# A change to a kernel

A Trainium2 kernel in Tile for eight cores. Each change is traced through the code before it is run; then its result is given, and at the end why.

## The inputs

From the reference program:

~~~python
kernel_name = 'mk_adaln_d1_jaxref_r8_846b46'
_drawn_inputs = setup_float32
def setup_float32(seed: int=0):
    np.random.seed(seed)
    _w = jnp.asarray
    def _L0_attn_setup():
        import jax, jax.numpy as jnp
        import numpy as np
        N_FILTERS = 128
        N_HEADS = 16
        key = jax.random.key(0)
        k1, k2, k3 = jax.random.split(key, 3)
        x = jax.random.normal(k1, (8, 128, N_FILTERS), dtype=jnp.float32)
        w_qkv = jax.random.normal(k2, (N_FILTERS, N_FILTERS * 3), dtype=jnp.float32) * (0.02 / N_FILTERS) ** 0.5
        w_out = jax.random.normal(k3, (N_FILTERS, N_FILTERS), dtype=jnp.float32) * (0.02 / N_FILTERS) ** 0.5
        return {'x': x, 'w_qkv': w_qkv, 'w_out': w_out}
    _L0_attn_in = _L0_attn_setup()
    def _L0_ffn_setup():
        import jax, jax.numpy as jnp
        import numpy as np
        TOP_K = 2
        EPS = 1e-20
        def _moe(x, w_router, w_gate, w_up, w_down):
            B, S, D = x.shape
            E = w_router.shape[1]
            xf = x.reshape(-1, D)
            T = xf.shape[0]
            scores = jax.nn.softmax(xf @ w_router, axis=-1)
            topk_w, topk_idx = jax.lax.top_k(scores, TOP_K)
            topk_w = topk_w / (jnp.sum(topk_w, axis=-1, keepdims=True) + EPS)
            comb = jnp.zeros((T, E), dtype=xf.dtype).at[jnp.arange(T)[:, None], topk_idx].set(topk_w)
            g = jnp.einsum('td,edh->eth', xf, w_gate)
            u = jnp.einsum('td,edh->eth', xf, w_up)
            h = jax.nn.silu(g) * u
            out_e = jnp.einsum('eth,ehd->etd', h, w_down)
            y = jnp.einsum('etd,te->td', out_e, comb)
            return y.reshape(B, S, D)
        key = jax.random.key(0)
        ks = jax.random.split(key, 5)
        B, S, D, E, H = (2, 256, 128, 8, 176)
        sd = 1.0 / np.sqrt(D)
        sh = 1.0 / np.sqrt(H)
        return {'x': jax.random.normal(ks[0], (B, S, D), dtype=jnp.float32), 'w_router': jax.random.normal(ks[1], (D, E), dtype=jnp.float32) * sd, 'w_gate': jax.random.normal(ks[2], (E, D, H), dtype=jnp.float32) * sd, 'w_up': jax.random.normal(ks[3], (E, D, H), dtype=jnp.float32) * sd, 'w_down': jax.random.normal(ks[4], (E, H, D), dtype=jnp.float32) * sh}
    _L0_ffn_in = _L0_ffn_setup()
    _L0_c = _w((lambda *s: np.random.randn(*s).astype(np.float32) * 0.05)(8, 128))
    _L0_wmod = _w((lambda *s: np.random.randn(*s).astype(np.float32) * 0.05)(128, 6 * 128) * 128 ** (-0.5))
    _d = {'L0_attn_x': _L0_attn_in['x'], 'L0_attn_w_qkv': _L0_attn_in['w_qkv'], 'L0_attn_w_out': _L0_attn_in['w_out'], 'L0_ffn_w_router': _L0_ffn_in['w_router'], 'L0_ffn_w_gate': _L0_ffn_in['w_gate'], 'L0_ffn_w_up': _L0_ffn_in['w_up'], 'L0_ffn_w_down': _L0_ffn_in['w_down'], 'L0_c': _L0_c, 'L0_wmod': _L0_wmod}
    _x0 = _d['L0_attn_x']
    _d['L0_attn_x'] = jax.random.normal(jax.random.fold_in(jax.random.key(0), 1), (8, 512, 128), dtype=_x0.dtype)
    del _x0
    return _d
def setup_float32(seed=0):
    import zlib
    import numpy as np
    out = dict(_drawn_inputs(seed))
    spreads = {}
    factors = {'L0_attn_w_qkv': 22.25, 'L0_attn_w_out': 22.821}
    for name, (base, spread) in spreads.items():
        noise = np.random.default_rng([zlib.crc32(name.encode()), seed]).standard_normal(out[name].shape)
        drawn = base * np.exp(spread * noise) if base else spread * noise
        out[name] = jnp.asarray(drawn.astype(out[name].dtype))
    for name, factor in factors.items():
        out[name] = (out[name] * factor).astype(out[name].dtype)
    return out
def setup_inputs():
    return {k: jnp.asarray(v).astype(jnp.bfloat16) for k, v in setup_float32(0).items()}
~~~

## The kernel

This version passes the check below.

~~~python
from contextlib import ExitStack
import concourse.bass as bass
from concourse import mybir
from concourse.kernels.custom_comms.operand import get_peer_info
from concourse.libnrt import PhysicalAddress, logical_to_physical_core_id
F32 = mybir.dt.float32
BF16 = mybir.dt.bfloat16
ACT = mybir.ActivationFunctionType
OP = mybir.AluOpType
PSUM = bass.MemoryType.PSUM
N = 512
D = 128
H = 16
E = 8
HID = 176
NJ = E * HID // 128
EPS = 1e-5
SCALE = 128.0 ** -0.5
LIMIT = (60.0 / SCALE) ** 2
def input_shard_spec():
    mesh = ("core_a", "core_b", "hbm")
    return {"L0_attn_x": (mesh, None, None), "L0_c": (mesh, None)}
def pieces():
    out = []
    for j in range(NJ):
        lo, hi = j * 128, (j + 1) * 128
        for e in range(lo // HID, (hi - 1) // HID + 1):
            a, b = max(lo, e * HID), min(hi, (e + 1) * HID)
            out.append((j, e, a - lo, b - lo, a - e * HID, b - e * HID))
    return out
CHUNKS = ((0, 0, 128), (1, 0, 128), (2, 0, 128), (3, 0, 128))
SHIPS = ((0, 3), (3, 4))
HOP = {("PE", "PE"): 0.02, ("PE", "DVE"): 0.21, ("PE", "ACT"): 0.21, ("DVE", "PE"): 0.19, ("DVE", "DVE"): 0.13,
       ("DVE", "ACT"): 0.15, ("DVE", "POOL"): 0.14, ("ACT", "PE"): 0.2, ("ACT", "DVE"): 0.12, ("ACT", "ACT"): 0.2,
       ("ACT", "POOL"): 0.15, ("POOL", "DVE"): 0.12, ("POOL", "PE"): 0.2, ("POOL", "ACT"): 0.15, ("POOL", "POOL"): 0.1}
class Op:
    def __init__(self, eng, dur, deps, emit, prio, takes=False):
        self.eng, self.dur, self.deps, self.emit, self.prio, self.takes = eng, dur, deps, emit, prio, takes
        self.start = self.end = None
        self.freed_by = None
def order_ops(ops, slots):
    free = dict.fromkeys(("PE", "ACT", "DVE", "POOL"), 0.0)
    left, taken, done = list(ops), [], []
    def ready(op):
        deps = op.deps
        if op.takes and len(taken) >= slots:
            deps = deps + [taken[-slots].freed_by]
        if any(d.end is None for d in deps):
            return None
        return max([0.0] + [d.end + HOP[d.eng, op.eng] for d in deps])
    while left:
        best = {}
        for op in left:
            r = ready(op)
            if r is None:
                continue
            best.setdefault(op.eng, []).append((max(r, free[op.eng]), op))
        picks = []
        for eng, cands in best.items():
            t0 = min(t for t, _ in cands)
            picks.append(min(((t, op) for t, op in cands if t <= t0 + 0.03), key=lambda c: (c[1].prio, c[0])))
        t, op = min(picks, key=lambda c: c[0])
        op.start, op.end = t, t + op.dur
        free[op.eng] = op.end
        if op.takes:
            taken.append(op)
        left.remove(op)
        done.append(op)
    return done
def kernel(tc, ins, outs):
    nc = tc.nc
    x_d, c_d = ins["L0_attn_x"], ins["L0_c"]
    out = outs[0]
    with ExitStack() as st:
        cp = st.enter_context(tc.tile_pool(name="const", bufs=1))
        wk = st.enter_context(tc.tile_pool(name="work", bufs=2))
        pp = st.enter_context(tc.tile_pool(name="probs", bufs=3))
        ps_s = st.enter_context(tc.tile_pool(name="ps_s", bufs=2, space=PSUM))
        ps_av = st.enter_context(tc.tile_pool(name="ps_av", bufs=1, space=PSUM))
        ps_m = st.enter_context(tc.tile_pool(name="ps_m", bufs=3, space=PSUM))
        xs = cp.tile([128, 4, D], BF16, name="xs")
        nc.sync.dma_start(out=xs[:], in_=x_d[0].rearrange("(p j) d -> p j d", p=128))
        cT = cp.tile([128, 1], BF16, name="cT")
        nc.scalar.dma_start(out=cT[:], in_=c_d[:, :].rearrange("o k -> k o"))
        x2 = cp.tile([64, D], BF16, name="x2")
        wmod = cp.tile([128, 6 * D], BF16, name="wmod")
        nc.scalar.dma_start(out=wmod[:], in_=ins["L0_wmod"][:, :])
        wqkv = cp.tile([128, 3 * D], BF16, name="wqkv")
        nc.sync.dma_start(out=wqkv[:], in_=ins["L0_attn_w_qkv"][:, :])
        wo = cp.tile([128, D], BF16, name="wo")
        nc.sync.dma_start(out=wo[:], in_=ins["L0_attn_w_out"][:, :])
        wr = cp.tile([128, E], BF16, name="wr")
        nc.sync.dma_start(out=wr[:], in_=ins["L0_ffn_w_router"][:, :])
        wg = cp.tile([128, E, HID], BF16, name="wg")
        nc.sync.dma_start(out=wg[:], in_=ins["L0_ffn_w_gate"].rearrange("e d h -> d e h"))
        wu = cp.tile([128, E, HID], BF16, name="wu")
        nc.sync.dma_start(out=wu[:], in_=ins["L0_ffn_w_up"].rearrange("e d h -> d e h"))
        wd = cp.tile([128, NJ, D], BF16, name="wd")
        nc.sync.dma_start(
            out=wd[:],
            in_=ins["L0_ffn_w_down"].rearrange("e h d -> (e h) d").rearrange("(j p) d -> p j d", p=128),
        )
        ET = mybir.EngineType
        st.enter_context(tc.manual_schedule(engines={ET.PE, ET.Activation, ET.DVE, ET.Pool}))
        nc.sync.dma_start(out=x2[:], in_=x_d[0].rearrange("(p j) d -> p j d", p=128)[64:128, 3, :])
        junk = cp.tile([128, 512], BF16, name="junk")
        nc.vector.memset(junk[:], 0.0)
        ident = cp.tile([128, 128], BF16, name="ident")
        nc.gpsimd.memset(ident[:], 1.0)
        nc.gpsimd.affine_select(out=ident[:], in_=ident[:], pattern=[[-1, 128]], compare_op=OP.is_equal,
                                fill=0.0, base=0, channel_multiplier=1)
        nhalf = cp.tile([128, 4], F32, name="nhalf")
        nc.gpsimd.memset(nhalf[:], -0.5)
        mask = cp.tile([128, 8], F32, name="mask")
        nc.gpsimd.memset(mask[:], 1.0)
        nc.gpsimd.affine_select(out=mask[:], in_=mask[:], pattern=[[-8, 8]], compare_op=OP.is_ge,
                                fill=0.0, base=0, channel_multiplier=1)
        nc.gpsimd.affine_select(out=mask[:], in_=mask[:], pattern=[[8, 8]], compare_op=OP.is_ge,
                                fill=0.0, base=7, channel_multiplier=-1)
        ind = cp.tile([128, 8], F32, name="ind")
        nc.gpsimd.memset(ind[:], 1.0)
        nc.gpsimd.affine_select(out=ind[:], in_=ind[:], pattern=[[-1, 8]], compare_op=OP.is_equal,
                                fill=0.0, base=-64, channel_multiplier=1)
        blk = cp.tile([64, 32], BF16, name="blk")
        nc.gpsimd.memset(blk[:], 0.0)
        nc.gpsimd.tensor_copy(out=blk[:, 0:8], in_=mask[0:64, :])
        P = pieces()
        qT = cp.tile([128, 2, N], BF16, name="qT")
        nc.vector.memset(qT[64:128], 0.0)
        kT = cp.tile([128, 2, N], BF16, name="kT")
        nc.vector.memset(kT[64:128], 0.0)
        wuz = cp.tile([128, len(P), 128], BF16, name="wuz")
        nc.vector.memset(wuz[:], 0.0)
        vt = cp.tile([128, 4, H, 9], BF16, name="vt")
        tc_ = cp.tile([128, 1], F32, name="tc_")
        nc.scalar.activation(out=tc_[:], in_=cT[:], func=ACT.Tanh, scale=0.5)
        ch = cp.tile([128, 1], F32, name="ch")
        nc.gpsimd.tensor_scalar(out=ch[:], in0=cT[:], scalar1=0.5, scalar2=None, op0=OP.mult)
        s1 = cp.tile([128, 128], BF16, name="s1")
        nc.scalar.activation(out=s1[:], in_=tc_[:].to_broadcast([128, 128]), func=ACT.Identity, scale=ch[:], bias=ch[:])
        warm = ps_s.tile([128, 512], F32, tag="s", name="warm")
        for i in range(7):
            nc.tensor.matmul(warm[:], lhsT=junk[:, 0:128], rhs=junk[:], start=True, stop=True)
        pmod = ps_m.tile([128, 512], F32, tag="m", name="pmod")
        for j in range(6):
            nc.tensor.matmul(pmod[:, j:j + 1], lhsT=wmod[:, j * D:(j + 1) * D], rhs=s1[:, 0:1], start=True, stop=True)
        for i, j in enumerate((2, 5)):
            nc.tensor.matmul(pmod[:, 128 * (i + 1):128 * (i + 2)], lhsT=s1[:], rhs=wmod[:, j * D:(j + 1) * D],
                             start=True, stop=True)
        for i in range(3):
            nc.tensor.matmul(warm[:], lhsT=junk[:, 0:128], rhs=junk[:], start=True, stop=True)
        st1 = cp.tile([128, 4, 6], F32, name="st1")
        mv1 = cp.tile([128, 4, 2], F32, name="mv1")
        ve1 = cp.tile([128, 4], F32, name="ve1")
        rs1 = cp.tile([128, 4], F32, name="rs1")
        for u in range(2):
            for t in (2 * u, 2 * u + 1):
                nc.vector.bn_stats(out=st1[:, t, :], in_=xs[:, t, :])
            for t in (2 * u, 2 * u + 1):
                nc.vector.bn_aggr(out=mv1[:, t, :], in_=st1[:, t, :])
            sl = slice(2 * u, 2 * u + 2)
            nc.vector.tensor_scalar(out=ve1[:, sl], in0=mv1[:, sl, 1], scalar1=EPS, scalar2=None, op0=OP.add)
            nc.gpsimd.tensor_tensor(out=rs1[:, sl], in0=ve1[:, sl], in1=nhalf[:, sl], op=OP.pow)
        xn = cp.tile([128, 4, D], BF16, name="xn1")
        ptr = ps_m.tile([128, 512], BF16, tag="m", name="ptr")
        modT = cp.tile([128, 6], F32, name="modT")
        m1 = cp.tile([128, 6], F32, name="m1")
        for t in range(4):
            if t == 2:
                nc.vector.tensor_copy(out=modT[:], in_=pmod[:, 0:6])
                nc.vector.tensor_scalar(out=m1[:], in0=modT[:], scalar1=1.0, scalar2=None, op0=OP.add)
            nc.vector.tensor_scalar(out=xn[:, t, :], in0=xs[:, t, :], scalar1=mv1[:, t, 0:1], scalar2=rs1[:, t:t + 1],
                                    op0=OP.subtract, op1=OP.mult)
            nc.tensor.transpose(ptr[:, t * 128:(t + 1) * 128], xn[:, t, :], ident[:])
        pm = cp.tile([128, 256], F32, name="pm")
        nc.scalar.copy(out=pm[:], in_=pmod[:, 128:384])
        hT = cp.tile([128, N], BF16, name="hT")
        nc.scalar.activation(out=hT[:, 0:256], in_=ptr[:, 0:256], func=ACT.Identity, scale=m1[:, 1:2],
                             bias=modT[:, 0:1])
        nc.vector.tensor_scalar(out=hT[:, 256:512], in0=ptr[:, 256:512], scalar1=m1[:, 1:2], scalar2=modT[:, 0:1],
                                op0=OP.mult, op1=OP.add)
        km = cp.tile([128, H, N], BF16, name="km")
        def mask_k(h):
            nc.vector.tensor_scalar(out=km[:, h, :], in0=kT[:, h // 8, :], scalar1=mask[:, h % 8:h % 8 + 1],
                                    scalar2=ind[:, h % 8:h % 8 + 1], op0=OP.mult, op1=OP.add)
        def project_qk(base, hf, name):
            t = ps_m.tile([128, 512], F32, tag="m", name=name)
            nc.tensor.matmul(t[0:64, :], lhsT=wqkv[:, base + hf * 64:base + (hf + 1) * 64], rhs=hT[:], start=True, stop=True)
            return t
        pk = project_qk(D, 0, "pk0")
        nc.vector.tensor_copy(out=kT[0:64, 0, :], in_=pk[0:64, :])
        pq = project_qk(0, 0, "pq0")
        nc.scalar.copy(out=qT[0:64, 0, :], in_=pq[0:64, :])
        for h in range(4):
            mask_k(h)
        pv = ps_m.tile([128, 512], F32, tag="m", name="pv")
        for t in range(4):
            nc.tensor.matmul(pv[:, t * 128:(t + 1) * 128], lhsT=hT[:, t * 128:(t + 1) * 128], rhs=wqkv[:, 2 * D:3 * D],
                             start=True, stop=True)
        nc.gpsimd.memset(vt[:, :, :, 8:9], 1.0)
        nc.scalar.copy(out=vt[:, :, :, 0:8], in_=pv[:].rearrange("p (t h e) -> p t h e", t=4, h=H))
        C = 128
        HG = 2
        NG = H // HG
        NC = N // C
        wgf = wg[:].rearrange("p e h -> p (e h)")
        gab = cp.tile([128, 256], F32, name="gab")
        sgn = cp.tile([128, 256], F32, name="sgn")
        wog = cp.tile([128, D], BF16, name="wog")
        gbh = cp.tile([128, 128], F32, name="gbh")
        wdg = cp.tile([128, NJ, D], BF16, name="wdg")
        sg, avs = {}, {}
        bank = ps_av.tile([128, 512], F32, name="bank")
        groups = [(ci, g) for ci, (_, _, n) in enumerate(CHUNKS) for g in range(H * n // 256)]
        def scores(G, s=None):
            ci, g = groups[G]
            tj, p0, n = CHUNKS[ci]
            hg = 256 // n
            if s is None:
                s = ps_s.tile([128, hg, 4, n], F32, tag="s", name="s")
            for i in range(hg):
                h = g * hg + i
                for kb in range(4):
                    nc.tensor.matmul(s[:, i, kb, :], lhsT=km[:, h, kb * 128:(kb + 1) * 128],
                                     rhs=qT[:, h // 8, tj * 128 + p0:tj * 128 + p0 + n], start=True, stop=True)
            sg[G] = s
        def probs(G):
            n = CHUNKS[groups[G][0]][2]
            p = pp.tile([128, 256 // n, 4, n], BF16, tag="p", name="p")
            nc.scalar.activation(out=p[:], in_=sg[G][:], func=ACT.Exp, scale=SCALE)
            sg[G] = p
        def values(G):
            ci, g = groups[G]
            n = CHUNKS[ci][2]
            hg = 256 // n
            if g == 0:
                avs[ci] = bank[0:n, 0:H * 9].rearrange("p (h e) -> p h e", h=H)
            for i in range(hg):
                h = g * hg + i
                for kb in range(4):
                    nc.tensor.matmul(avs[ci][:, h, :], lhsT=sg[G][:, i, kb, :], rhs=vt[:, kb, h, :],
                                     start=(kb == 0), stop=(kb == 3))
        sq = cp.tile([64, 2, 2, N], BF16, name="sq")
        safe = cp.tile([1, 1], mybir.dt.int32, name="safe")
        def square(i, hf):
            src = (qT, kT)[i]
            nc.gpsimd.tensor_tensor(out=sq[:, i, hf, :], in0=src[0:64, hf, :], in1=src[0:64, hf, :], op=OP.mult)
        def opening():
            mask_k(4)
            mask_k(5)
            pk1 = project_qk(D, 1, "pk1")
            pq1 = project_qk(0, 1, "pq1")
            nc.gpsimd.tensor_scalar(out=sgn[:], in0=pm[:], scalar1=0.0, scalar2=2.0, op0=OP.is_ge, op1=OP.mult)
            nc.gpsimd.tensor_scalar(out=sgn[:], in0=sgn[:], scalar1=-1.0, scalar2=None, op0=OP.add)
            nc.gpsimd.tensor_tensor(out=gab[:], in0=pm[:], in1=sgn[:], op=OP.mult)
            nc.gpsimd.tensor_scalar(out=gab[:], in0=gab[:], scalar1=0.25, scalar2=None, op0=OP.max)
            nc.gpsimd.tensor_tensor(out=gab[:], in0=gab[:], in1=sgn[:], op=OP.mult)
            nc.gpsimd.tensor_tensor(out=wog[:], in0=wo[:], in1=gab[:, 0:128], op=OP.mult)
            nc.gpsimd.tensor_scalar(out=gbh[:], in0=gab[:, 128:256], scalar1=0.5, scalar2=None, op0=OP.mult)
            square(0, 0)
            square(1, 0)
            yield
            mask_k(6)
            mask_k(7)
            nc.vector.tensor_copy(out=kT[0:64, 1, :], in_=pk1[0:64, :])
            square(1, 1)
            yield
            mask_k(8)
            mask_k(9)
            nc.vector.tensor_copy(out=qT[0:64, 1, :], in_=pq1[0:64, :])
            square(0, 1)
            for i, (j, e, a, b, ha, hb) in enumerate(P):
                nc.gpsimd.tensor_copy(out=wuz[:, i, a:b], in_=wu[:, e, ha:hb])
            yield
            mask_k(10)
            mask_k(11)
            yield
            mask_k(12)
            mask_k(13)
            pn = ps_m.tile([128, N], F32, tag="m", name="pn")
            for i in range(2):
                for hf in range(2):
                    r = 32 * (2 * i + hf)
                    nc.tensor.matmul(pn[r:r + 32, :], lhsT=blk[:], rhs=sq[:, i, hf, :], start=True, stop=True)
            nrm = cp.tile([128, 1], BF16, name="nrm")
            nc.vector.tensor_reduce(out=nrm[:], in_=pn[:], axis=mybir.AxisListType.X, op=OP.max)
            mask_k(14)
            mask_k(15)
            yield
            pw = ps_m.tile([1, 128], F32, tag="m", name="pw")
            nc.tensor.matmul(pw[:], lhsT=nrm[:], rhs=ident[:], start=True, stop=True)
            row = cp.tile([1, 128], F32, name="row")
            nc.vector.tensor_copy(out=row[:], in_=pw[:])
            both = cp.tile([1, 64], F32, name="both")
            nc.vector.tensor_tensor(out=both[:], in0=row[:, 0:64], in1=row[:, 64:128], op=OP.mult)
            peak = cp.tile([1, 1], F32, name="peak")
            nc.vector.tensor_reduce(out=peak[:], in_=both[:], axis=mybir.AxisListType.X, op=OP.max)
            nc.vector.tensor_scalar(out=safe[:], in0=peak[:], scalar1=LIMIT, scalar2=None, op0=OP.is_le)
            yield
        neg = cp.tile([128, 2, 4, 128], BF16, name="neg")
        def with_row_max():
            flag = nc.values_load(safe[0:1, 0:1], min_val=0, max_val=1)
            with tc.If(flag < 1):
                s0, s1_ = sg[NG], sg[NG + 1]
                nc.vector.memset(neg[:], 0.0)
                for hf in range(2):
                    with tc.For_i(0, 8, 1) as j:
                        for qb in range(4):
                            full = (s0, s1_)[qb // 2][:].rearrange("p a b c -> p (a b c)")[:, (qb % 2) * N:(qb % 2 + 1) * N]
                            nc.tensor.matmul(full, lhsT=qT[:, hf, qb * 128:(qb + 1) * 128],
                                             rhs=km[:, bass.ds(j + 8 * hf, 1), :].rearrange("p a n -> p (a n)"),
                                             start=True, stop=True)
                            nc.vector.tensor_reduce(out=neg[:, hf, qb, bass.ds(j + 64, 1)], in_=full,
                                                    axis=mybir.AxisListType.X, op=OP.max)
                nc.vector.tensor_scalar(out=neg[:], in0=neg[:], scalar1=-1.0, scalar2=None, op0=OP.mult)
                for hf in range(2):
                    pt = ps_m.tile([128, N], BF16, tag="m", name="pt")
                    for qb in range(4):
                        nc.tensor.transpose(pt[:, qb * 128:(qb + 1) * 128], neg[:, hf, qb, :], ident[:])
                    nc.vector.tensor_copy(out=qT[64:128, hf, :], in_=pt[64:128, :])
                redo = cp.tile([128, HG, 4, C], BF16, name="redo")
                for hf in range(2):
                    with tc.For_i(0, 8 // HG, 1) as g:
                        for i in range(HG):
                            h = g * HG + (8 * hf + i)
                            for kb in range(4):
                                nc.tensor.matmul(
                                    s0[:, i, kb, :],
                                    lhsT=km[:, bass.ds(h, 1), kb * 128:(kb + 1) * 128].rearrange("p a n -> p (a n)"),
                                    rhs=qT[:, hf, 0:C], start=True, stop=True)
                        nc.scalar.activation(out=redo[:], in_=s0[:], func=ACT.Exp, scale=SCALE)
                        for i in range(HG):
                            h = g * HG + (8 * hf + i)
                            for kb in range(4):
                                nc.tensor.matmul(
                                    avs[0][:, bass.ds(h, 1), :].rearrange("p a n -> p (a n)"), lhsT=redo[:, i, kb, :],
                                    rhs=vt[:, kb, bass.ds(h, 1), :].rearrange("p a n -> p (a n)"),
                                    start=(kb == 0), stop=(kb == 3))
                for G in (NG, NG + 1):
                    scores(G, sg[G])
        scores(0)
        scores(1)
        q = opening()
        for G in range(NG):
            probs(G)
            next(q, None)
            scores(G + 2)
            values(G)
        with_row_max()
        na = sum(n == 128 for _, _, n in CHUNKS)
        recv = cp.tile([128, 8, na, D], BF16, name="recv")
        ysb = cp.tile([128, na, D], BF16, name="ysb")
        recv2 = cp.tile([64, 8, 2, D], BF16, name="recv2")
        ysb2 = cp.tile([64, 2, D], BF16, name="ysb2")
        ops = []
        def op(eng, dur, deps, emit, prio, takes=False):
            o = Op(eng, dur, deps, emit, prio, takes)
            ops.append(o)
            return o
        def finish(ci, av_done):
            tj, p0, C = CHUNKS[ci]
            T = {}
            w = C / 128
            def new(pool, shape, dt, name, **kw):
                T[name] = pool.tile(shape, dt, tag=name + str(C), name=name, **kw)
                return T[name]
            chain, mid, late = ci * 0.01, 20 + ci, 20 + ci
            prio = chain
            res = (xs[:, tj, :] if C == 128 else xs[0:64, tj, :] if p0 == 0 else x2[:])
            po, pa = bank[:, 144:208].bitcast(BF16), bank[0:C, 208:336]
            pt, pr = bank[:, 336:400].bitcast(BF16), bank[0:C, 400:408]
            def e_rl():
                new(wk, [C, H, 1], F32, "rl")
                nc.vector.reciprocal(out=T["rl"][:], in_=avs[ci][:, :, 8:9])
            def e_o():
                new(wk, [C, H, 8], BF16, "o")
                nc.vector.tensor_tensor(out=T["o"][:], in0=avs[ci][:, :, 0:8], in1=T["rl"][:].to_broadcast([C, H, 8]),
                                        op=OP.mult)
            def e_to():
                nc.tensor.transpose(po[:, 0:C], T["o"][:].rearrange("p h e -> p (h e)"), ident[0:C, 0:C])
            last = ci == len(CHUNKS) - 1
            def e_oT():
                new(wk, [128, C], BF16, "oT")
                if last:
                    nc.scalar.copy(out=T["oT"][:], in_=po[:, 0:C])
                else:
                    nc.vector.tensor_copy(out=T["oT"][:], in_=po[:, 0:C])
            def e_pa():
                nc.tensor.matmul(pa, lhsT=T["oT"][:], rhs=wog[:], start=True, stop=True)
            def e_x1():
                new(wk, [C, D], F32, "x1")
                nc.vector.tensor_tensor(out=T["x1"][:], in0=pa, in1=res, op=OP.add)
            def e_bn():
                new(wk, [C, 6], F32, "st2")
                nc.vector.bn_stats(out=T["st2"][:], in_=T["x1"][:])
            def e_ag():
                new(wk, [C, 2], F32, "mv2")
                nc.vector.bn_aggr(out=T["mv2"][:], in_=T["st2"][:])
            def e_ve():
                new(wk, [C, 1], F32, "ve2")
                nc.vector.tensor_scalar(out=T["ve2"][:], in0=T["mv2"][:, 1:2], scalar1=EPS, scalar2=None, op0=OP.add)
            def e_rs():
                new(wk, [C, 1], F32, "rs2")
                nc.gpsimd.tensor_tensor(out=T["rs2"][:], in0=T["ve2"][:], in1=nhalf[0:C, 0:1], op=OP.pow)
            def e_xn():
                new(wk, [C, D], BF16, "xn2")
                nc.vector.tensor_scalar(out=T["xn2"][:], in0=T["x1"][:], scalar1=T["mv2"][:, 0:1], scalar2=T["rs2"][:],
                                        op0=OP.subtract, op1=OP.mult)
            def e_pt():
                nc.tensor.transpose(pt[:, 0:C], T["xn2"][:], ident[0:C, 0:C])
            def e_h2():
                new(wk, [128, C], BF16, "h2")
                if last:
                    nc.scalar.activation(out=T["h2"][:], in_=pt[:, 0:C], func=ACT.Identity, scale=m1[:, 4:5],
                                         bias=modT[:, 3:4])
                    return
                nc.vector.tensor_scalar(out=T["h2"][:], in0=pt[:, 0:C], scalar1=m1[:, 4:5], scalar2=modT[:, 3:4],
                                        op0=OP.mult, op1=OP.add)
            def e_pr():
                nc.tensor.matmul(pr, lhsT=T["h2"][:], rhs=wr[:], start=True, stop=True)
            def e_top():
                new(wk, [C, 8], F32, "top")
                nc.vector.max(out=T["top"][:], in_=pr)
            def e_lg():
                new(wk, [C, E], F32, "lg")
                if last:
                    nc.scalar.copy(out=T["lg"][:], in_=pr)
                    return
                nc.vector.tensor_copy(out=T["lg"][:], in_=pr)
            def e_nm():
                new(wk, [C, 1], F32, "nm")
                nc.vector.tensor_scalar(out=T["nm"][:], in0=T["top"][:, 0:1], scalar1=-1.0, scalar2=None, op0=OP.mult)
            def e_ex():
                new(wk, [C, E], F32, "ex")
                new(wk, [C, 1], F32, "z")
                nc.scalar.activation(out=T["ex"][:], in_=T["lg"][:], func=ACT.Exp, bias=T["nm"][:], accum_out=T["z"][:])
            def e_es():
                new(wk, [C, E], F32, "es")
                new(wk, [C, 1], F32, "s12")
                nc.vector.scalar_tensor_tensor(out=T["es"][:], in0=T["lg"][:], scalar=T["top"][:, 1:2], in1=T["ex"][:],
                                               op0=OP.is_ge, op1=OP.mult, accum_out=T["s12"][:])
            def e_sz():
                new(wk, [C, 1], F32, "sz")
                nc.vector.scalar_tensor_tensor(out=T["sz"][:], in0=T["z"][:], scalar=1e-20, in1=T["s12"][:],
                                               op0=OP.mult, op1=OP.add)
            def e_rc():
                nc.vector.reciprocal(out=T["sz"][:], in_=T["sz"][:])
            def e_cb():
                new(wk, [C, E], BF16, "cb")
                nc.vector.tensor_scalar(out=T["cb"][:], in0=T["es"][:], scalar1=T["sz"][:], scalar2=None, op0=OP.mult)
            d = av_done
            for eng, dur, fn in (("DVE", 0.165, e_rl), ("DVE", 0.2, e_o), ("PE", 0.07, e_to), ("ACT" if last else "DVE", 0.15, e_oT),
                                 ("PE", 0.07, e_pa), ("DVE", 0.2, e_x1), ("DVE", 0.2, e_bn), ("DVE", 0.075, e_ag),
                                 ("DVE", 0.07, e_ve), ("POOL", 0.51, e_rs), ("DVE", 0.256, e_xn), ("PE", 0.07, e_pt),
                                 ("ACT" if last else "DVE", 0.25, e_h2)):
                d = op(eng, dur, [d], fn, prio)
            h2 = d
            pr_ = op("PE", 0.03, [h2], e_pr, prio)
            top = op("DVE", 0.075, [pr_], e_top, prio)
            lg = op("ACT" if last else "DVE", 0.075, [pr_], e_lg, prio + 0.001)
            nm = op("DVE", 0.07, [top], e_nm, prio)
            d = op("ACT", 0.29, [nm, lg], e_ex, prio)
            d = op("DVE", 0.14, [d], e_es, prio)
            for dur, fn in ((0.07, e_sz), (0.075, e_rc), (0.135, e_cb)):
                d = op("DVE", dur, [d], fn, prio)
            cbd = d
            EB = 512 // C
            xes, pbs = [], []
            def e_pb(e):
                def f():
                    T["pb", e] = ps_m.tile([128, EB, C], F32, tag="m", name="pb")
                    for i in range(EB):
                        nc.tensor.matmul(T["pb", e][:, i, :], lhsT=T["cb"][:, e + i:e + i + 1].to_broadcast([C, 128]),
                                         rhs=ident[0:C, 0:C], start=True, stop=True)
                return f
            def e_xe(e):
                def f():
                    if e == 0:
                        new(wk, [128, E, C], BF16, "xe")
                    nc.vector.tensor_tensor(out=T["xe"][:, e:e + EB, :], in0=T["pb", e][:],
                                            in1=T["h2"][:].unsqueeze(1).to_broadcast([128, EB, C]), op=OP.mult)
                return f
            for e in range(0, E, EB):
                pb = op("PE", EB * 0.066 * max(w, 0.6), [cbd], e_pb(e), mid, takes=True)
                x = op("DVE", 0.602, [pb, h2], e_xe(e), mid - 0.5)
                pb.freed_by = x
                xes.append(x)
                pbs.append(pb)
            dst = ysb[:, ci, :] if C == 128 else ysb2[:, int(p0 > 0), :]
            def e_y():
                nc.vector.tensor_tensor(out=dst, in0=T["py"], in1=T["x1"][:], op=OP.add)
            if last:
                WB = 512 // C
                spans = [(j0, min(WB, NJ - j0)) for j0 in range(0, NJ, WB)]
                def e_gt():
                    T["gt"] = [ps_s.tile([128, 2, WB, C], F32, tag="s", name="gt") for _ in range(2)]
                def gslot(j0):
                    i = j0 // WB
                    return T["gt"][i // 2][:, i % 2]
                def e_g(j0, n):
                    def f():
                        if j0 == 0:
                            e_gt()
                        for i in range(n):
                            j = j0 + i
                            nc.tensor.matmul(gslot(j0)[:, i, :], lhsT=wgf[:, j * 128:(j + 1) * 128], rhs=T["h2"][:],
                                             start=True, stop=True)
                    return f
                def e_th(j0, n):
                    def f():
                        tg = T["tg", j0] = wk.tile([128, WB, C], F32, tag="tgw", name="tgw", bufs=3)
                        nc.scalar.activation(out=tg[:, 0:n], in_=gslot(j0)[:, 0:n], func=ACT.Tanh, scale=0.5)
                    return f
                def e_hg(j0, n):
                    def f():
                        hg = T["hg", j0] = wk.tile([128, WB, C], BF16, tag="hgw", name="hgw", bufs=3)
                        nc.vector.scalar_tensor_tensor(out=hg[:, 0:n], in0=T["tg", j0][:, 0:n], scalar=1.0,
                                                       in1=gslot(j0)[:, 0:n], op0=OP.add, op1=OP.mult)
                    return f
                def e_u(j0, n):
                    def f():
                        u = T["u", j0] = ps_m.tile([128, WB, C], F32, tag="m", name="u")
                        for i in range(n):
                            mine = [(i_, q[1]) for i_, q in enumerate(P) if q[0] == j0 + i]
                            for k, (i_, e) in enumerate(mine):
                                nc.tensor.matmul(u[:, i, :], lhsT=wuz[:, i_, :], rhs=T["xe"][:, e, :], start=(k == 0),
                                                 stop=(k == len(mine) - 1))
                    return f
                def e_hh(j0, n):
                    def f():
                        if j0 == 0:
                            new(wk, [128, NJ, C], BF16, "hh")
                        nc.vector.tensor_tensor(out=T["hh"][:, j0:j0 + n], in0=T["hg", j0][:, 0:n],
                                                in1=T["u", j0][:, 0:n], op=OP.mult)
                    return f
                def e_py(j0, n):
                    def f():
                        if j0 == 0:
                            full = T["gt"][1][:, 1].rearrange("p a c -> p (a c)")
                            T["py"] = full[0:C, 0:D]
                        for j in range(j0, j0 + n):
                            nc.tensor.matmul(T["py"], lhsT=T["hh"][:, j, :], rhs=wdg[:, j, :], start=(j == 0),
                                             stop=(j == NJ - 1))
                    return f
                py = None
                for j0, n in spans:
                    lx = max(q[1] for q in P if j0 <= q[0] < j0 + n)
                    npc = sum(j0 <= q[0] < j0 + n for q in P)
                    g = op("PE", n * 0.06 * max(w, 0.7), [h2, exped[len(groups) - 1]], e_g(j0, n), 3 + j0 * 0.01)
                    th = op("ACT", 0.05 + n * C / 1200, [g], e_th(j0, n), 1 + j0 * 0.01)
                    hg = op("DVE", 0.07 + n * C / 960, [th], e_hg(j0, n), 30 + j0 * 0.01)
                    u = op("PE", npc * 0.06 * max(w, 0.7), [xes[lx // EB]], e_u(j0, n), late + j0 * 0.01, takes=True)
                    hh = op("DVE", 0.07 + n * C / 960, [hg, u], e_hh(j0, n), late - 0.25 + j0 * 0.01)
                    u.freed_by = hh
                    py = op("PE", n * 0.06, [hh] + ([py] if py else []), e_py(j0, n), late + 0.3)
                return op("DVE", 0.2, [py], e_y, late + 0.3)
            JB = 256 // C
            hhs = []
            def e_g(j0, n):
                def f():
                    gu = T["gu", j0] = ps_m.tile([128, 2, JB, C], F32, tag="m", name="gu")
                    for i in range(n):
                        j = j0 + i
                        nc.tensor.matmul(gu[:, 0, i, :], lhsT=wgf[:, j * 128:(j + 1) * 128], rhs=T["h2"][:],
                                         start=True, stop=True)
                return f
            def e_u(j0, n):
                def f():
                    gu = T["gu", j0]
                    for i in range(n):
                        mine = [(i_, q[1]) for i_, q in enumerate(P) if q[0] == j0 + i]
                        for k, (i_, e) in enumerate(mine):
                            nc.tensor.matmul(gu[:, 1, i, :], lhsT=wuz[:, i_, :], rhs=T["xe"][:, e, :], start=(k == 0),
                                             stop=(k == len(mine) - 1))
                return f
            def e_th(j0, n):
                def f():
                    tg = T["tg", j0] = wk.tile([128, JB, C], F32, tag="tg", name="tg", bufs=4)
                    nc.scalar.activation(out=tg[:, 0:n], in_=T["gu", j0][:, 0, 0:n], func=ACT.Tanh, scale=0.5)
                return f
            def e_hg(j0, n):
                def f():
                    hg = T["hg", j0] = wk.tile([128, JB, C], BF16, tag="hg", name="hg", bufs=4)
                    nc.vector.scalar_tensor_tensor(out=hg[:, 0:n], in0=T["tg", j0][:, 0:n], scalar=1.0,
                                                   in1=T["gu", j0][:, 0, 0:n], op0=OP.add, op1=OP.mult)
                return f
            def e_hh(j0, n):
                def f():
                    if j0 == 0:
                        new(wk, [128, NJ, C], BF16, "hh")
                    nc.vector.tensor_tensor(out=T["hh"][:, j0:j0 + n], in0=T["hg", j0][:, 0:n],
                                            in1=T["gu", j0][:, 1, 0:n], op=OP.mult)
                return f
            for j0 in range(0, NJ, JB):
                n = min(JB, NJ - j0)
                lx = max(q[1] for q in P if j0 <= q[0] < j0 + n)
                npc = sum(j0 <= q[0] < j0 + n for q in P)
                g = op("PE", n * 0.06 * max(w, 0.7), [h2] + pbs, e_g(j0, n), late + j0 * 0.01, takes=True)
                u = op("PE", npc * 0.06 * max(w, 0.7), [g, xes[lx // EB]], e_u(j0, n), late - 0.5 + j0 * 0.01)
                th = op("ACT", 0.05 + n * C / 1200, [g], e_th(j0, n), 1 + j0 * 0.01)
                hg = op("DVE", 0.07 + n * C / 960, [th], e_hg(j0, n), late + j0 * 0.01)
                hh = op("DVE", 0.07 + n * C / 960, [hg, u], e_hh(j0, n), late - 0.25 + j0 * 0.01)
                g.freed_by = hh
                hhs.append(hh)
            def e_py():
                T["py"] = ps_m.tile([C, D], F32, tag="m", name="py")[:]
                for j in range(NJ):
                    nc.tensor.matmul(T["py"], lhsT=T["hh"][:, j, :], rhs=wdg[:, j, :], start=(j == 0), stop=(j == NJ - 1))
            py = op("PE", NJ * 0.06, hhs, e_py, late + 0.3, takes=True)
            y = op("DVE", 0.2, [py], e_y, late + 0.3)
            py.freed_by = y
            return y
        def e_wdg():
            nc.gpsimd.tensor_tensor(out=wdg[:], in0=wd[:], in1=gbh[:].unsqueeze(1).to_broadcast([128, NJ, D]), op=OP.mult)
        cc = []
        def open_collective():
            nc.gpsimd.memset(recv[:], 0.0)
            if na < 4:
                nc.gpsimd.memset(recv2[:], 0.0)
            cc.append(st.enter_context(tc.collective(replica_groups=[list(range(8))], shared_outs=[recv[:], recv2[:]],
                                                     sems=4)))
        def ship(k, dst, src, first):
            def f():
                sem = cc[0].sems[k]
                for arm in tc.SwitchCoreId([ET.Pool], n=128):
                    rank = arm.logical % 8
                    root = PhysicalAddress.from_phys(
                        logical_to_physical_core_id(arm.logical - rank, arm.node_id_4), node_id=arm.node_id_4)
                    if rank:
                        peer = get_peer_info(arm.pa, root)
                        cc[0].remote_dma(dst[:, rank], src, remote_sem=sem, pid=peer.peer_pid,
                                         routing_id=peer.peer_routing_id, dma_engine_mask=peer.peer_dma_mask)
                    else:
                        if first:
                            cc[0].wait_entry_barrier(synchronizes=[])
                        inc = 0
                        for r in range(1, 8):
                            peer = PhysicalAddress.from_phys(
                                logical_to_physical_core_id(arm.logical + r, arm.node_id_4), node_id=arm.node_id_4)
                            inc += bin(get_peer_info(peer, root).peer_dma_mask).count("1")
                        cc[0].wait_inc(sem, inc, acquire=[dst[:, 1:8]])
            return f
        def store(dst, mine, theirs):
            nc.sync.dma_start(out=dst[:, 0], in_=mine)
            nc.sync.dma_start(out=dst[:, 1:8], in_=theirs)
        full = out[:, :, :].rearrange("r (p j) d -> p r j d", p=128)
        av_done = {}
        scored, exped, valued = {}, {}, {}
        none = Op("ACT", 0, [], None, 0)
        none.end = 0.0
        for G in range(NG, len(groups)):
            ci, g = groups[G]
            n = CHUNKS[ci][2]
            if G >= NG + 2:
                scored[G] = op("PE", 0.53 if n == 128 else 0.75, [exped[G - 2]], lambda G=G: scores(G), 10 + G * 0.001)
            deps = [scored[G]] if G in scored else [none]
            if G - 3 in valued:
                deps.append(valued[G - 3])
            exped[G] = op("ACT", 0.904, deps, lambda G=G: probs(G), 10 + G * 0.001)
            valued[G] = op("PE", 0.22 if n == 128 else 0.42, [exped[G]], lambda G=G: values(G), 5 + G * 0.001)
            if G + 1 == len(groups) or groups[G + 1][0] != ci:
                av_done[ci] = valued[G]
        av_done[0] = none
        ys = []
        for ci in range(len(CHUNKS)):
            first_op = len(ops)
            ys.append(finish(ci, av_done[ci]))
            read = ops[first_op + 1]
            for G in range(NG, len(groups)):
                if groups[G] == (ci + 1, 0):
                    valued[G].deps.append(read)
        pows = [o for o in ops if o.eng == "POOL"]
        wdg_op = op("POOL", 2.9, [pows[0]], e_wdg, 1.5)
        opened = op("POOL", 4.0, [pows[1], wdg_op], open_collective, 50)
        shipped = [opened]
        for o in pows[2:]:
            opened.deps = opened.deps
        for k, (ci, cj) in enumerate(SHIPS):
            if CHUNKS[ci][2] == 128:
                dst, src, mine = recv[:, :, ci:cj, :], ysb[:, ci:cj, :], ysb[:, ci:cj, :]
                o_dst = full[:, :, ci:cj, :]
            else:
                i = int(CHUNKS[ci][1] > 0)
                dst, src, mine = recv2[:, :, i, :], ysb2[:, i, :], ysb2[:, i, :]
                o_dst = full[64 * i:64 * i + 64, :, 3, :]
            def f(k=k, dst=dst, src=src, mine=mine, o_dst=o_dst):
                ship(k, dst, src, k == 0)()
                store(o_dst, mine, dst[:, 1:8])
            shipped.append(op("POOL", 1.2, [shipped[-1], ys[cj - 1]], f, 60))
        for o in ops:
            if o.emit is e_wdg:
                continue
        plan = order_ops(ops, 3)
        for o in plan:
            o.emit()
~~~

## The check

Each version is built for the chip and then run in the instruction-level simulator with its race detector on. The run must end, and the outputs must be finite and agree with the reference within bounds. A version can fail by a data race, a semaphore race, a deadlock, NaN or inf, wrong values, a read of memory that it has not written, or a refusal by the build. The simulator fills memory that was never written with NaN and refuses most reads of bytes that still belong to an earlier tile. Tile gives a tile its slot at its first write; tiles of one tag take their slots in the order in which the code first writes them, while other ready work may be reordered; a deadlock over slots is found when the kernel is built. The race detector takes semaphore waits and drains, with what follows from them, as order. Queue order serves between TensorE's matmuls and transposes, except in the row-tile case below; on another engine it does not order a compute instruction's write after an earlier compute instruction's read, whatever the distance. It also counts as data races, when nothing orders them, two engines on one PSUM bank and 32-partition quadrant, reads included; two matmuls from different row tiles of one tiling mode into one bank and quadrant; and two Pool instructions in which different Q7 cores both read or both write the same 16 partitions, the cores being counted from each operand's start partition. A wait on an engine's compute instruction covers its earlier compute instructions. Most reads of SBUF or PSUM bytes last written under another tensor's name are refused, padding included.

## Change 1, to the kernel above

~~~diff
--- before.py
+++ after.py
@@ -30,6 +30,7 @@
     return out
 CHUNKS = ((0, 0, 128), (1, 0, 128), (2, 0, 128), (3, 0, 128))
 SHIPS = ((0, 3), (3, 4))
+PATIENCE = 0.1
 HOP = {("PE", "PE"): 0.02, ("PE", "DVE"): 0.21, ("PE", "ACT"): 0.21, ("DVE", "PE"): 0.19, ("DVE", "DVE"): 0.13,
        ("DVE", "ACT"): 0.15, ("DVE", "POOL"): 0.14, ("ACT", "PE"): 0.2, ("ACT", "DVE"): 0.12, ("ACT", "ACT"): 0.2,
        ("ACT", "POOL"): 0.15, ("POOL", "DVE"): 0.12, ("POOL", "PE"): 0.2, ("POOL", "ACT"): 0.15, ("POOL", "POOL"): 0.1}
@@ -58,7 +59,10 @@
         picks = []
         for eng, cands in best.items():
             t0 = min(t for t, _ in cands)
-            picks.append(min(((t, op) for t, op in cands if t <= t0 + 0.03), key=lambda c: (c[1].prio, c[0])))
+            t, op = min(((t, op) for t, op in cands if t <= t0 + (PATIENCE if op.prio < 1 else 0.03)),
+                        key=lambda c: (c[1].prio, c[0]))
+            small = [(u, o) for u, o in cands if u + o.dur <= t + 0.03]
+            picks.append(min(small, key=lambda c: (c[1].prio, c[0])) if small else (t, op))
         t, op = min(picks, key=lambda c: c[0])
         op.start, op.end = t, t + op.dur
         free[op.eng] = op.end
@@ -73,7 +77,7 @@
     out = outs[0]
     with ExitStack() as st:
         cp = st.enter_context(tc.tile_pool(name="const", bufs=1))
-        wk = st.enter_context(tc.tile_pool(name="work", bufs=2))
+        wk = st.enter_context(tc.tile_pool(name="work", bufs=4))
         pp = st.enter_context(tc.tile_pool(name="probs", bufs=3))
         ps_s = st.enter_context(tc.tile_pool(name="ps_s", bufs=2, space=PSUM))
         ps_av = st.enter_context(tc.tile_pool(name="ps_av", bufs=1, space=PSUM))
@@ -352,7 +356,7 @@
         ysb = cp.tile([128, na, D], BF16, name="ysb")
         recv2 = cp.tile([64, 8, 2, D], BF16, name="recv2")
         ysb2 = cp.tile([64, 2, D], BF16, name="ysb2")
-        ops = []
+        ops, bank_free = [], []
         def op(eng, dur, deps, emit, prio, takes=False):
             o = Op(eng, dur, deps, emit, prio, takes)
             ops.append(o)
@@ -386,13 +390,17 @@
                 else:
                     nc.vector.tensor_copy(out=T["oT"][:], in_=po[:, 0:C])
             def e_pa():
-                nc.tensor.matmul(pa, lhsT=T["oT"][:], rhs=wog[:], start=True, stop=True)
+                nc.tensor.matmul(pa, lhsT=ident[0:C, 0:C], rhs=res, start=True, stop=False)
+                nc.tensor.matmul(pa, lhsT=T["oT"][:], rhs=wog[:], start=False, stop=True)
             def e_x1():
                 new(wk, [C, D], F32, "x1")
-                nc.vector.tensor_tensor(out=T["x1"][:], in0=pa, in1=res, op=OP.add)
+                if last:
+                    nc.scalar.copy(out=T["x1"][:], in_=pa)
+                else:
+                    nc.vector.tensor_copy(out=T["x1"][:], in_=pa)
             def e_bn():
                 new(wk, [C, 6], F32, "st2")
-                nc.vector.bn_stats(out=T["st2"][:], in_=T["x1"][:])
+                nc.vector.bn_stats(out=T["st2"][:], in_=pa)
             def e_ag():
                 new(wk, [C, 2], F32, "mv2")
                 nc.vector.bn_aggr(out=T["mv2"][:], in_=T["st2"][:])
@@ -404,7 +412,7 @@
                 nc.gpsimd.tensor_tensor(out=T["rs2"][:], in0=T["ve2"][:], in1=nhalf[0:C, 0:1], op=OP.pow)
             def e_xn():
                 new(wk, [C, D], BF16, "xn2")
-                nc.vector.tensor_scalar(out=T["xn2"][:], in0=T["x1"][:], scalar1=T["mv2"][:, 0:1], scalar2=T["rs2"][:],
+                nc.vector.tensor_scalar(out=T["xn2"][:], in0=pa, scalar1=T["mv2"][:, 0:1], scalar2=T["rs2"][:],
                                         op0=OP.subtract, op1=OP.mult)
             def e_pt():
                 nc.tensor.transpose(pt[:, 0:C], T["xn2"][:], ident[0:C, 0:C])
@@ -421,23 +429,17 @@
             def e_top():
                 new(wk, [C, 8], F32, "top")
                 nc.vector.max(out=T["top"][:], in_=pr)
-            def e_lg():
-                new(wk, [C, E], F32, "lg")
-                if last:
-                    nc.scalar.copy(out=T["lg"][:], in_=pr)
-                    return
-                nc.vector.tensor_copy(out=T["lg"][:], in_=pr)
             def e_nm():
                 new(wk, [C, 1], F32, "nm")
-                nc.vector.tensor_scalar(out=T["nm"][:], in0=T["top"][:, 0:1], scalar1=-1.0, scalar2=None, op0=OP.mult)
+                nc.vector.reduce_max(out=T["nm"][:], in_=pr, axis=mybir.AxisListType.X, negate=True)
             def e_ex():
                 new(wk, [C, E], F32, "ex")
                 new(wk, [C, 1], F32, "z")
-                nc.scalar.activation(out=T["ex"][:], in_=T["lg"][:], func=ACT.Exp, bias=T["nm"][:], accum_out=T["z"][:])
+                nc.scalar.activation(out=T["ex"][:], in_=pr, func=ACT.Exp, bias=T["nm"][:], accum_out=T["z"][:])
             def e_es():
-                new(wk, [C, E], F32, "es")
+                new(wk, [C, E], BF16, "es")
                 new(wk, [C, 1], F32, "s12")
-                nc.vector.scalar_tensor_tensor(out=T["es"][:], in0=T["lg"][:], scalar=T["top"][:, 1:2], in1=T["ex"][:],
+                nc.vector.scalar_tensor_tensor(out=T["es"][:], in0=pr, scalar=T["top"][:, 1:2], in1=T["ex"][:],
                                                op0=OP.is_ge, op1=OP.mult, accum_out=T["s12"][:])
             def e_sz():
                 new(wk, [C, 1], F32, "sz")
@@ -445,32 +447,34 @@
                                                op0=OP.mult, op1=OP.add)
             def e_rc():
                 nc.vector.reciprocal(out=T["sz"][:], in_=T["sz"][:])
-            def e_cb():
-                new(wk, [C, E], BF16, "cb")
-                nc.vector.tensor_scalar(out=T["cb"][:], in0=T["es"][:], scalar1=T["sz"][:], scalar2=None, op0=OP.mult)
             d = av_done
-            for eng, dur, fn in (("DVE", 0.165, e_rl), ("DVE", 0.2, e_o), ("PE", 0.07, e_to), ("ACT" if last else "DVE", 0.15, e_oT),
-                                 ("PE", 0.07, e_pa), ("DVE", 0.2, e_x1), ("DVE", 0.2, e_bn), ("DVE", 0.075, e_ag),
+            free = list(bank_free)
+            for eng, dur, fn in (("DVE", 0.165, e_rl), ("DVE", 0.2, e_o), ("PE", 0.07, e_to),
+                                 ("ACT" if last else "DVE", 0.15, e_oT), ("PE", 0.14, e_pa)):
+                d = op(eng, dur, [d] + (free if fn is e_pa else []), fn, prio)
+            pa_ = d
+            x1 = op("ACT" if last else "DVE", 0.2, [pa_], e_x1, 0.9)
+            for eng, dur, fn in (("DVE", 0.2, e_bn), ("DVE", 0.075, e_ag),
                                  ("DVE", 0.07, e_ve), ("POOL", 0.51, e_rs), ("DVE", 0.256, e_xn), ("PE", 0.07, e_pt),
-                                 ("ACT" if last else "DVE", 0.25, e_h2)):
+                                 ("ACT" if last else "DVE", 0.28, e_h2)):
                 d = op(eng, dur, [d], fn, prio)
+                if fn is e_xn:
+                    bank_free[:] = [x1, d]
             h2 = d
             pr_ = op("PE", 0.03, [h2], e_pr, prio)
-            top = op("DVE", 0.075, [pr_], e_top, prio)
-            lg = op("ACT" if last else "DVE", 0.075, [pr_], e_lg, prio + 0.001)
-            nm = op("DVE", 0.07, [top], e_nm, prio)
-            d = op("ACT", 0.29, [nm, lg], e_ex, prio)
-            d = op("DVE", 0.14, [d], e_es, prio)
-            for dur, fn in ((0.07, e_sz), (0.075, e_rc), (0.135, e_cb)):
-                d = op("DVE", dur, [d], fn, prio)
-            cbd = d
+            nm = op("DVE", 0.075, [pr_], e_nm, prio)
+            top = op("DVE", 0.075, [pr_], e_top, prio + 0.001)
+            d = op("ACT", 0.29, [nm], e_ex, prio)
+            cbd = op("DVE", 0.14, [d, top], e_es, prio)
+            sz = op("DVE", 0.07, [cbd], e_sz, 0.95)
+            rinv = op("DVE", 0.075, [sz], e_rc, 0.95)
             EB = 512 // C
             xes, pbs = [], []
             def e_pb(e):
                 def f():
                     T["pb", e] = ps_m.tile([128, EB, C], F32, tag="m", name="pb")
                     for i in range(EB):
-                        nc.tensor.matmul(T["pb", e][:, i, :], lhsT=T["cb"][:, e + i:e + i + 1].to_broadcast([C, 128]),
+                        nc.tensor.matmul(T["pb", e][:, i, :], lhsT=T["es"][:, e + i:e + i + 1].to_broadcast([C, 128]),
                                          rhs=ident[0:C, 0:C], start=True, stop=True)
                 return f
             def e_xe(e):
@@ -488,7 +492,8 @@
                 pbs.append(pb)
             dst = ysb[:, ci, :] if C == 128 else ysb2[:, int(p0 > 0), :]
             def e_y():
-                nc.vector.tensor_tensor(out=dst, in0=T["py"], in1=T["x1"][:], op=OP.add)
+                nc.vector.scalar_tensor_tensor(out=dst, in0=T["py"], scalar=T["sz"][:], in1=T["x1"][:], op0=OP.mult,
+                                               op1=OP.add)
             if last:
                 WB = 512 // C
                 spans = [(j0, min(WB, NJ - j0)) for j0 in range(0, NJ, WB)]
@@ -553,7 +558,7 @@
                     hh = op("DVE", 0.07 + n * C / 960, [hg, u], e_hh(j0, n), late - 0.25 + j0 * 0.01)
                     u.freed_by = hh
                     py = op("PE", n * 0.06, [hh] + ([py] if py else []), e_py(j0, n), late + 0.3)
-                return op("DVE", 0.2, [py], e_y, late + 0.3)
+                return op("DVE", 0.26, [py, rinv, x1], e_y, late + 0.3)
             JB = 256 // C
             hhs = []
             def e_g(j0, n):
@@ -607,7 +612,7 @@
                 for j in range(NJ):
                     nc.tensor.matmul(T["py"], lhsT=T["hh"][:, j, :], rhs=wdg[:, j, :], start=(j == 0), stop=(j == NJ - 1))
             py = op("PE", NJ * 0.06, hhs, e_py, late + 0.3, takes=True)
-            y = op("DVE", 0.2, [py], e_y, late + 0.3)
+            y = op("DVE", 0.26, [py, rinv, x1], e_y, late + 0.3)
             py.freed_by = y
             return y
         def e_wdg():
~~~

### Trace

1. The diff, hunk by hunk.
   - `PATIENCE = 0.1` is a planner constant.
   - `order_ops` widens the look-ahead for ops with `prio < 1` and lets a small op go first. This changes emission order only.
   - The `work` pool goes from 2 to 4 buffers in SBUF.
   - `bank_free` is a new list of ops.
   - `e_pa` becomes two matmuls into `bank[0:C, 208:336]`. `e_x1` copies `pa`, on ACT for the last chunk. `e_bn` and `e_xn` read `pa` in PSUM.
   - `lg` is removed. `e_nm`, `e_ex` and `e_es` read `pr = bank[0:C, 400:408]`, and `es` becomes BF16.
   - `cb` is removed. The op chain is rebuilt, with `x1`, `sz` and `rinv` as side ops. `e_pb` reads `es`.
   - `e_y` multiplies `py` by `sz` and adds `x1`. Its deps gain `rinv` and `x1`, in both branches.

2. Planner. Can the new pick emit an op before its dependency? `ready` still returns None if any `d.end is None`, and candidates come only from non-None results, so every emitted op follows its deps. `small` is drawn from the same `cands`, and the start used is that candidate's own `max(r, free)`. Start times stay at or above `free[eng]`. This closes, but any hazard not listed in `deps` now rests on planned times; steps 4, 6 and 7 test those.

3. `e_pa`: `matmul(pa, lhsT=ident[0:C, 0:C], rhs=res, start=True, stop=False)`, then `matmul(pa, lhsT=T["oT"], rhs=wog, start=False, stop=True)`. With C=128, `res = xs[:, tj, :]` is BF16 [128,128], and ident.T @ res is `res` exactly in FP32. The Trainium skill's PSUM page says that `first_mm` clears the bits of the whole 2 KiB bank on the written quadrants, and that a later matmul adds only where the bit is set. Can another matmul with start into `bank` fall between the two? PE is under `manual_schedule`, and both are emitted in one call of `e_pa`, so nothing lies between. Does the first one break an open group? `values(G)` emits kb=0..3 for a head in one call, and the transposes and `pr` are single instructions. No group in `bank` is open across an emit. The clear leaves data alone, so the `avs` columns 0:144 remain. Accumulation is right.

4. `pa` is now read later. Is it overwritten by chunk ci+1 first? Readers are `e_x1`, `e_bn` and `e_xn`. `bank_free[:] = [x1, d]` is set when `fn is e_xn`, with d the xn op; bn precedes xn through the chain. The next `finish` takes `free = list(bank_free)` and adds it to the deps of `e_pa`. For chunk 0 the list is empty; for chunk 1 it holds chunk 0's x1 and xn; for chunk 3, chunk 2's. The order of emission is therefore enforced, and Tile's dependency tracking turns it into waits. Closed by the `(free if fn is e_pa else [])` expression.

5. Two engines in one bank. For the last chunk ACT copies `pa` while DVE runs `bn_stats` on it, and ACT's Exp reads `pr` beside DVE's `max`. The PSUM page counts read against read as a collision. All these views are slices of the one tile `bank`, and Tile serializes any same-bank pair of two engines within a tensor. PE's `values` of the next chunk into `bank` falls under the same tracking. Closed, at the cost of time.

6. `pr` now has long-lived readers: `e_nm`, `e_top`, `e_ex`, `e_es`. Nothing in `deps` makes `e_pr(ci+1)` wait for `e_es(ci)`. Planned times: chunk 0 has `av_done` none; its chain to h2 is about 2.3 us plus hops, roughly 4 us, and es about 1 us after. Chunk 1's `av_done` is `valued[15]`, after eight exps of 0.904, about 7.2 us, and its own chain adds about 4 us before `e_pr`. Es of chunk 0 stands near 5 us and `e_pr` of chunk 1 near 11. For chunks 1 to 2 and 2 to 3 the same spacing of about 7.2 us holds, since each has eight exps between. Chain prio is 0 to 0.03, so bulk work at 20 cannot repeatedly pass es; one op already running on DVE delays it by about 0.6 us at most. A Pool delay from wdg (2.9 us) ends before `pows[1]` is needed. The gap does not close up.

7. Other unlisted orders. `po` and `pt` are read at once by `e_oT` and `e_h2`, with the same 7 us gap. `py` does not list `wdg_op`; wdg is the only ready Pool op after `pows[0]`, near 3 us, while chunk 0's `e_py` needs all six `hh` and comes several microseconds later. `read = ops[first_op + 1]` must still be `e_o`: the first two ops appended in `finish` are `e_rl` and `e_o`, so it is. `pows` selects `eng == "POOL"`, still one `e_rs` per chunk.

8. Slots. Can the new deps make a cycle through `ps_m`? `py` is freed by `y`, and `y` waits for `rinv` and `x1`; neither takes a slot. `pb`, `gu`, `u` and `py` keep their `freed_by`. `tg` and `hg` have 4 buffers, and with at most three `gu` held, `g` number 4 already waits for `hh` number 1. For the last chunk, NJ=11 and WB=4 give three spans, with 3 buffers of `tgw`. Four buffers on the other tags give each of four chunks its own slot, so `x1`, `sz`, `z` and `es` cannot be recycled before `e_y`. Space: among the biggest tags are xe 2048 B and hh 2816 B; two more copies of everything add roughly 15 KiB to a total well under 208 KiB.

9. Operand legality. `bn_stats`, `tensor_scalar` and `tensor_copy` read FP32 PSUM on DVE, and ACT reads PSUM; all are allowed. In `e_es`, `in0=pr` is the only PSUM tensor, `scalar` is a pointer in SBUF, and `in1=T["ex"]` is SBUF. In `e_y`, `py` is the only PSUM tensor. Outputs are in SBUF, so BF16 is free. `accum_out` s12 stays F32, so accumulation is not low precision. `reduce_max(..., negate=True)` is a new keyword; the Trainium skill does not say what it does. Its evident sense is minus the maximum, which is what the Exp bias needs. An unknown keyword would stop the build; this is the residual risk.

10. Values. Is moving the normalisation legal? xe = es·h2, u is linear in xe, hh = hg·u with hg free of the routing weights, and py is linear in hh. A factor per token passes through, and in `py` [C, D] the token is the partition, matching `sz` [C,1]. `e_rc` puts the reciprocal in `sz`, and `y` depends on `rinv`, so the multiply reads the reciprocal. `es` is at most 1 and its BF16 rounding has the same relative size as that of `cb`. The mask `pr >= top[:, 1:2]` compares the same FP32 values. `top` is in the deps of `cbd`, and `nm` in those of ex. No remaining line reads `lg` or `cb`.

11. Weighing. The riskiest access is the delayed read of `pr` in `e_es`, closed by the eight exps between chunks and the chain's prio. The reuse of `pa` is closed by `bank_free`, and the accumulation by the adjacent emission. What remains is the unseen `negate` keyword. The forecast is a pass.

Verdict before the run: it passes the check (chance of passing: 88 in 100).

### Result

The version passed the check.

## Why change 1 passed

A near version deadlocked:

~~~text
concourse.bass_interp.DeadlockException: Deadlock detected!
Tile x1_1384 (needed by I-1385, InstTensorTensor from kernel.py::396) is waiting for a slot of tag 'x1128' of pool 'work' (bufs=2); all of that tag's slots are held by x1_1156, x1_898.
Tile gu_1417 (needed by I-1418, InstMatmult from kernel.py::568) is waiting for a slot of tag 'm' of pool 'ps_m' (bufs=3); all of that tag's slots are held by gu_1404, pb_1379, py_1386.
If the tiles on a line above must be live at the same time, raise bufs= for their tag or give some of them another tag.
[cut]
~~~

From that version to this one (the hunks that bear on the fault; 9 others are left out):

~~~diff
--- before.py
+++ after.py
@@ -31,5 +31,5 @@
 CHUNKS = ((0, 0, 128), (1, 0, 128), (2, 0, 128), (3, 0, 128))
 SHIPS = ((0, 3), (3, 4))
-PATIENCE = 0.25
+PATIENCE = 0.1
 HOP = {("PE", "PE"): 0.02, ("PE", "DVE"): 0.21, ("PE", "ACT"): 0.21, ("DVE", "PE"): 0.19, ("DVE", "DVE"): 0.13,
        ("DVE", "ACT"): 0.15, ("DVE", "POOL"): 0.14, ("ACT", "PE"): 0.2, ("ACT", "DVE"): 0.12, ("ACT", "ACT"): 0.2,
@@ -78,5 +78,5 @@
     with ExitStack() as st:
         cp = st.enter_context(tc.tile_pool(name="const", bufs=1))
-        wk = st.enter_context(tc.tile_pool(name="work", bufs=2))
+        wk = st.enter_context(tc.tile_pool(name="work", bufs=4))
         pp = st.enter_context(tc.tile_pool(name="probs", bufs=3))
         ps_s = st.enter_context(tc.tile_pool(name="ps_s", bufs=2, space=PSUM))
~~~

The easiest place to break was the slots of the `work` pool. `order_ops` counts only the `takes` ops against `slots`, so nothing in `deps` makes a later chunk's `x1` follow the `y` that last reads an earlier one. `manual_schedule` covers DVE, so its instructions keep the emitted order.

In the near version `work` has `bufs=2`. The message shows `x1_1384` waiting while `x1_1156` and `x1_898` hold both slots of tag `x1128`. Three `x1` tiles in this order are likely chunks 0, 1 and 2. The oldest is released only after its `e_y`. `py_1386` has a later id than the stuck `InstTensorTensor` I-1385, and an `e_y` reading that tile likely stands behind it on DVE. `gu_1417` is then stuck because `gu_1404`, `pb_1379` and `py_1386` cannot be drained.

The rule, from the message and code: tiles live together need as many slots, and with a smaller limit the release must be emitted before the reusing write on the in-order engine. `bufs=4` meets it: `CHUNKS` has four entries and each tag made by `new` gets one tile per chunk, so no `x1` waits for a slot, whatever order the planner picks. `PATIENCE` going from 0.25 to 0.1 can also change the order; which of the two would have sufficed alone is not run.

On a chip. No chip run of this version is shown, and a pass in the simulator leaves that open.

The trace in hindsight. The forecast was right. Step 8 decided it: four buffers give each of four chunks its own slot. It framed this as recycled data, whereas the near run shows a build-time deadlock. Step 8's "two more copies of everything" is false: `tg`, `hg`, `tgw` and `hgw` carry their own `bufs`, so they do not grow; the other tags add about 13 KiB. Step 11 ranked the delayed read of `pr` as the riskiest access; the near run broke instead on the slot of `x1`, which step 11 does not weigh. Step 2 sent unlisted hazards to steps 4, 6 and 7 and left the `work` slots out of that list. Step 6 rests on estimated times; the pass settles it for this plan. Its "about 2.3 us" to h2 is slightly high: the listed durations sum to about 2.19 us, and with about 2 us of hops its "roughly 4 us" stands. The pass also settles step 9's doubt over `negate=True`.

To carry over. When a hand-made planner reorders ops across chunks, check every pool tag whose slots the planner does not model: either it has a slot for each chunk that can be live, or the release must be emitted before the reusing write on the in-order engine.
